# A change to a kernel

A Trainium2 kernel in raw Bass for eight cores. Each change is traced through the code before it is run; then its result is given, and at the end why.

## The inputs

The reference program's inputs, by name, type and shape, before any split over the cores:

~~~text
x: float32 [16, 128, 256]
ctx_512: float32 [16, 128, 64]
L0_xattn_Wc: float32 [256, 256]
L0_xattn_bc: float32 [256]
L0_ffn_gate_w: float32 [8, 256]
L0_ffn_w1: float32 [8, 256, 176]
L0_ffn_w3: float32 [8, 256, 176]
L0_ffn_w2: float32 [8, 176, 256]
L0_ffn_sw1: float32 [256, 352]
L0_ffn_sw3: float32 [256, 352]
L0_ffn_sw2: float32 [352, 256]
L1_ffn_router_w: float32 [256, 32]
L1_ffn_router_bias: float32 [32]
L1_ffn_w_gate: float32 [32, 256, 128]
L1_ffn_w_up: float32 [32, 256, 128]
L1_ffn_w_down: float32 [32, 128, 256]
L1_ffn_sw_gate: float32 [256, 256]
L1_ffn_sw_up: float32 [256, 256]
L1_ffn_sw_down: float32 [256, 256]
L2_xattn_Wq: float32 [256, 256]
L2_xattn_Wkv_expand: float32 [512, 64]
L2_xattn_Wout: float32 [256, 256]
L2_ffn_w_gate_up: float32 [2048, 256]
L2_ffn_w_proj: float32 [256, 1024]
L3_ffn_gate_w: float32 [8, 256]
L3_ffn_gate_bias: float32 [8]
L3_ffn_shared_gw: float32 [704, 256]
L3_ffn_shared_dw: float32 [256, 352]
L3_ffn_up_w: float32 [8, 352, 256]
L3_ffn_down_w: float32 [8, 256, 176]
~~~

## The kernel

This version passes the check below. Parts that the changes do not touch are left out, as marked.

~~~python
from collections import namedtuple
from contextlib import ExitStack
import numpy as np
import concourse.bass as bass
from concourse import mybir
from concourse.alu_op_type import AluOpType as ALU
F32 = mybir.dt.float32
F32R = mybir.dt.float32r
BF16 = mybir.dt.bfloat16
ACT = mybir.ActivationFunctionType
AX = mybir.AxisListType.X
CORES = 8
P = 128
NT = 2
T = NT * P
D = 256
KD = D // P
CD = 64
UNITS = 2 * NT
# ... lines 20 to 25 left out
STRIP = 32
class Attention:
    def __init__(self, name, index, d, ng, own_kv, src, to_x, stats, keys, step):
        self.name, self.index, self.d, self.ng, self.slot = name, index, d, ng, P // ng
        self.own_kv = own_kv
# ... lines 31 to 36 left out
ATT = {
# ... lines 38 to 65 left out
def with_quant(stages, chunks, start):
# ... lines 67 to 69 left out
    at = [start + round(j * (len(stages) - 1 - start) / n) for j in range(n)]
    res = []
    for i, e in enumerate(stages):
        res.append(e)
        for j in range(n):
            if at[j] == i:
                res += [(q, chunks[j - late], 0) for q, late in (("Qk", 2), ("Qs", 1), ("Qa", 0), ("Qg", 0))
                        if 0 <= j - late < len(chunks)]
    return res
N_GU = KD * 2 * 8 * P
TQ_G = 64
TQ_C = 512
N_TQ = (N_GU + 8 * D) // TQ_C
# ... lines 83 to 89 stand in the diff
         "A2": with_quant(order(2), range(BEFORE_A2, N_TQ), 0), "A3": with_others(order(4), [("H", i, 0) for i in F3_EARLY], 8, 12)}
TURNED = {a: [e[:2] for e in ORDER[a] if e[0] in ("T", "R", "O", "Qs")] for a in ORDER}
EI = 176
SHARED = 2 * EI
# ... lines 94 to 98 left out
W_UP, W_DOWN, W_C = KD * P, 2 * KD * P, 2 * KD * P + D
# ... lines 100 to 102 left out
F0 = Experts(NB8, 0, 0, 1, 0)
F1 = Experts(NB32, NB8, NB8, 3, 1)
# ... lines 105 to 112 left out
RAW, RING = 4, 8
HELD = 6
DOWN_BEHIND = 3
LAG = 2
# ... lines 117 to 122 left out
    between, after, downs = [], [], []
# ... lines 124 to 139 left out
BETWEEN, AFTER, DOWNS = blocks_of_step(NB8)
# ... lines 141 to 144 left out
def weighed(f):
    return f in (F0, F3)
LIN_N = {"gate0": 8, "wc": 256, "router1": 32, "wq": 256, "wkv": 512, "wout": 256, "gate3": 8}
LIN_K = {k: 1 if k == "wkv" else KD for k in LIN_N}
LIN_AT = {k: sum(LIN_N[j] * LIN_K[j] for j in list(LIN_N)[:i]) for i, k in enumerate(LIN_N)}
LW_C = sum(LIN_N[k] * LIN_K[k] for k in LIN_N)
LW_PARTS = (slice(0, LIN_AT["router1"]), slice(LIN_AT["router1"], LW_C))
TURNS = ["wc", "F0", "F1", "wq", "wout", "F2", "F3"]
TURN_LN = {"F0": 1, "F1": 3, "wq": 4, "F2": 5, "F3": 7}
PRODUCTS = ["wc", "F0", "F1", "wq", "wout", "F3"]
ROUTER = {"F0": "gate0", "F1": "router1", "F3": "gate3"}
FIRST_TILE_EARLY = ("F1", "F3")
KEYS1_AT = 9
# ... lines 158 to 165 stand in the diff
    "ln_xn ln_t ln_hi ln_lo ln_mm ln_out wcb "
    "re wgt wts wtt wtk sel sw "
    "kx kt k2 vu kv_t kv_hi kv_lo kv_mm kv_out ku_hi ku ku_t k2own "
    "axn qh qhi qlo tq q1 f mx rq q2 st ex pv ot tb rd on o qpad "
    "w0 w1 w2 w3 d0 d1 d2 d3 d4 d5 d6 d7 whi wlo gate gu sil mul wb ah al dn y ones sq ss ms rms acc half xhalf "
# ... lines 171 to 179 stand in the diff
def build(nc, x, ctx, lw, bias_c, bias_r, bias_g, wb, qw, out):
    stack = ExitStack()
    with stack:
        def sb(name, shape, dt=F32, where=stack):
            return where.enter_context(nc.sbuf_tensor(name, shape, dt))
        X = sb("X", [P, NT, D])
        CTX = sb("CTX", [P, NT, CD])
        XN = sb("XN", [P, NT, D])
        AO = sb("AO", [P, NT, D])
        XT = sb("XT", [P, 2, KD, T], F32R)
        LW = sb("LW", [P, 2, LW_C], F32R)
        WS = sb("WS", [P, RAW, W_DOWN])
        WH = sb("WH", [P, RING, W_DOWN], F32R)
        WL = sb("WL", [P, RING, W_DOWN], F32R)
        WD = sb("WD", [P, RING, D])
        IDENT = sb("IDENT", [P, P])
        GROUP = sb("GROUP", [P, P], BF16)
        IDENTR = sb("IDENTR", [P, P], F32R)
# ... lines 198 to 223 left out
        KS1 = {"A1": sb("KS1_A1", [P, UNITS, 4 * P], F32R)}
        VU = {"A1": sb("VU_A1", [P, UNITS, 4, STRIP])}
        WQ = sb("WQ", [P, N_GU + NBQ * D], F32R)
        KU = sb("KU", [P, 2, BANK], F32R)
        KK = sb("KK", [P, NT, D])
        KX = KU[:, 0]
        XTC = KU[0:CD, 1].rearrange("p (h t) -> p h t", h=2)
        with ExitStack() as first_keys:
            KS1["A0"] = sb("KS1_A0", [P, UNITS, 2 * P], F32R, first_keys)
            VU["A0"] = sb("VU_A0", [P, UNITS, 2, STRIP], F32, first_keys)
        KS2 = sb("KS2", [P, UNITS, 4, 2, P], F32R)
        VU["A2"] = sb("VU_A2", [P, UNITS, 8, STRIP])
# ... lines 236 to 250 left out
        B = [stack.enter_context(nc.psum_tensor(f"B{i}", [P, BANK], F32)) for i in range(8)]
        S = Semaphores(*(stack.enter_context(nc.semaphore(n)) for n in SEMAPHORES))
# ... lines 253 to 256 left out
        def turn_at(name):
            return NT * TURNS.index(name)
        def turn_bank(name, t):
            return B[(6 if name in FFN else 0) + t]
        def xn_at(name):
            return NT * list(TURN_LN).index(name)
        def mm_at(name):
            return sum(1 if p in FFN else NT for p in PRODUCTS[:PRODUCTS.index(name)])
        def out_at(name):
            return sum(NT for p in PRODUCTS[:PRODUCTS.index(name)] if p not in FFN)
# ... lines 267 to 270 left out
        def tokens(t):
            return bass.ts(t, P)
        def slots(view, a):
            return view.rearrange("p (j g s) -> p j g s", j=4, g=a.ng)
        def heads(view, a):
            return view.rearrange("p (g j d) -> p j g d", g=a.ng, j=4)
# ... lines 277 to 295 stand in the diff
        @block.sync
        def _(sp):
            sp.dma_start(X[:, 0], x[0]).then_inc(S.ld_x0, 16)
            sp.dma_start(CTX[:], ctx.rearrange("b p d -> p b d")).then_inc(S.ld_c, 16)
# ... lines 300 to 304 left out
            def down_weights(idx):
                if idx >= RING:
                    sp.wait_ge(S.dn, step_of(idx - RING) + 1)
                sp.dma_start(WD[:, idx % RING], wb[idx][:, W_DOWN:]).then_inc(DSEM[idx % RING], 16)
            def quant_load(c):
                ge(sp, S.q_g, c - 1)
                sp.dma_start(QA[:, c % 2], qw[:, bass.ts(c, TQ_C)]).then_inc((S.ld_q0, S.ld_q1)[c % 2], 16)
# ... lines 312 to 347 left out
        def _(pool):
# ... lines 349 to 368 left out
            def zero_keys(name):
                nc.gpsimd.memset(KS1[name][:].bitcast(F32), 0.0).then_inc(S.pad, 1)
                const(nc.gpsimd.memset(VU[name][:], 0.0))
            def values(name):
# ... lines 373 to 376 left out
                nc.gpsimd.tensor_copy(VU[name][:, :, :, 0:a.d], of_ctx).then_inc(S.vu, 1)
            def own_values_zero():
                a = ATT["A2"]
                const(nc.gpsimd.memset(VU["A2"][:], 0.0))
                nc.gpsimd.memset(VU["A2"][:, :, :, a.d:a.d + 1], 1.0).then_inc(S.vu, 1)
# ... lines 382 to 385 left out
            def housekeeping(i):
                if i == HOUSE_AT:
                    pool.wait_ge(S.o, UNITS)
# ... lines 389 to 396 left out
            def own_keys(n):
                a, b, u, k = ATT["A2"], n // 2, n % 2, n % 2
                src, dst = heads(KK[:, b, bass.ts(u, P)], a), slots(KU[:, k], a)
                if n == 0:
                    pool.wait_ge(S.kt, 2)
                    pool.wait_ge(S.kv_mm, NT)
                    nc.gpsimd.memset(KU[:].bitcast(F32), -1.0).then_inc(S.pad, 1)
                    pool.wait_ge(S.pad, 4)
                pool.wait_ge(S.kv_out, b + 1)
# ... lines 406 to 409 left out
                nc.gpsimd.tensor_tensor(dst[:, :, :, 2 * a.d:3 * a.d], src, dst[:, :, :, 0:a.d].bitcast(F32),
                                        ALU.subtract).then_inc(S.ku, 1)
            def query_pads(a):
# ... lines 413 to 415 left out
                last.then_inc(S.qpad, 1)
            def split_low(idx):
                pool.wait_ge(S.whi, idx + 1)
                for half in range(2):
                    cols = bass.ts(half, W_UP)
                    last = nc.gpsimd.tensor_tensor(WL[:, idx % RING, cols], WS[:, idx % RAW, cols],
                                                   WH[:, idx % RING, cols].bitcast(F32), ALU.subtract)
                last.then_inc(S.wlo, 1)
            def linear_low(part):
                pool.wait_ge(S.lwh, part + 1)
                cols = LW_PARTS[part]
                nc.gpsimd.tensor_tensor(LW[:, 1, cols], LWRAW[:, cols], LW[:, 0, cols].bitcast(F32), ALU.subtract).then_inc(S.lwl, 1)
# ... lines 428 to 442 left out
            def quant(stage, c):
                k = c % 2
                if stage == "Qd":
                    pool.wait_ge(S.q_s, c + 1)
                    nc.gpsimd.tensor_tensor(QD[:, k], QS[:, k], QU[:, k], ALU.subtract).then_inc(S.q_d, 1)
                if stage == "Qr":
                    pool.wait_ge(S.q_d, c + 1)
                    nc.gpsimd.tensor_tensor(QS[:, k], QU[:, k], QD[:, k], ALU.add).then_inc(S.q_r, 1)
            def beside_attention(a):
                for stage, n, _ in ORDER[a]:
# ... lines 453 to 457 left out
                    if (a, stage, n) == ("A1", "O", 1):
                        root(3, 0)
            def group_ones():
                nc.gpsimd.memset(GROUP[:], 0.0).then_inc(S.group, 1)
                for g in range(P // TQ_G):
                    pool.wait_ge(S.group, g + 1)
                    nc.gpsimd.memset(GROUP[bass.ts(g, TQ_G), bass.ts(g, TQ_G)], 1.0).then_inc(S.group, 1)
                pool.wait_ge(S.group, 1 + P // TQ_G)
            def experts(f):
                for i in range(f.n):
                    for b in downs_of_step(f, i - 1):
                        if f.w + b + RING < NW:
                            split_low(f.w + b + RING)
# ... lines 471 to 478 stand in the diff
            query_pads(ATT["A0"])
            zero_keys("A0")
            for t in range(NT):
                root(0, t)
            values("A0")
# ... lines 484 to 487 left out
            pool.wait_ge(S.qh, UNITS)
            for t in range(NT):
                nc.gpsimd.tensor_tensor(X[:, t], X[:, t], BC[:], ALU.add).then_inc(S.wcb, 1)
            zero_keys("A1")
            values("A1")
# ... lines 493 to 495 left out
            pool.wait_ge(S.ln_xn, xn_at("F0") + NT)
# ... lines 497 to 528 left out
        def _(act):
            def split_high(idx):
                act.wait_ge(WSEM[idx % RAW], 16 * (idx // RAW + 1))
                if idx >= RING:
                    act.wait_ge(S.dn, step_of(idx - RING) + 1)
                nc.scalar.copy(WH[:, idx % RING], WS[:, idx % RAW]).then_inc(S.whi, 1)
            def linear_high(part):
                act.wait_ge(S.ld_lw, 16)
                nc.scalar.copy(LW[:, 0, LW_PARTS[part]], LWRAW[:, LW_PARTS[part]]).then_inc(S.lwh, 1)
# ... lines 538 to 552 left out
            def rounded_mask(n):
                act.wait_ge(S.mask, 2)
                nc.scalar.copy((MQ, MK)[n][:], (KK, AO)[n][:].rearrange("p t d -> p (t d)")).then_inc(S.mask, 1)
            def high(name):
                for t in range(NT):
                    act.wait_ge(S.ln_t, turn_at(name) + t + 1)
                    nc.scalar.copy(XT[:, 0, :, tokens(t)], turn_bank(name, t)[:, 0:D].rearrange("p (c q) -> p c q", c=KD)).then_inc(S.ln_hi, 1)
            def query_high(a, xbase, n):
                b, u = n // 2, n % 2
                if n == 0:
                    act.wait_ge(S.qpad, a.index + 1)
# ... lines 564 to 566 left out
                else:
                    act.wait_ge(S.ln_out, out_at("wq") + b + 1)
                    src = AO[:, b, bass.ts(u, P)]
                nc.scalar.copy(slots(QX[:, n], a)[:, :, :, 2 * a.d:3 * a.d], heads(src, a)).then_inc(S.qhi, 1)
            def quant(stage, c):
                k = c % 2
                if stage == "Qa":
                    act.wait_ge((S.ld_q0, S.ld_q1)[k], 16 * (c // 2 + 1))
                    ge(act, S.q_m, c - 1)
                    ge(act, S.q_r, c - 1)
                    nc.scalar.activation(QU[:, k], QA[:, k], ACT.Abs).then_inc(S.q_a, 1)
                if stage == "Qg":
                    ge(act, S.q_out, c - 1)
                    nc.scalar.activation(QG[:, k], QA[:, k], ACT.Sign).then_inc(S.q_g, 1)
            def attention(a, xbase=None):
# ... lines 582 to 584 left out
                for stage, n, s in ORDER[a.name]:
                    u0, q0 = a.unit + n, a.step + n * a.ng
                    if stage == "T":
# ... lines 588 to 590 left out
                        nc.scalar.copy(QXT1[:, n % 2], B[4 + TURNED[a.name].index(("T", n)) % 2][:]).then_inc(S.q1, 1)
                        if n + 1 < UNITS:
                            query_high(a, xbase, n + 1)
                    if stage == "R":
# ... lines 595 to 597 left out
                        nc.scalar.copy(QXT2[:, n % 2], B[4 + TURNED[a.name].index(("R", n)) % 2][:]).then_inc(S.q2, 1)
# ... lines 599 to 602 left out
                    if stage == "P" and s == a.ng - 1:
# ... lines 604 to 606 left out
                        nc.scalar.copy(OT[:, n % 2, 0:a.ng * P], B[6 + n % 2][:, 0:a.ng * P]).then_inc(S.ot, 1)
                    quant(stage, n)
# ... lines 609 to 612 left out
            def exponentials(f):
                if f is F0:
                    act.wait_ge(S.re, 1)
                    nc.scalar.activation(R8[1][:], R8[0][:], ACT.Exp).then_inc(S.ep, 1)
                else:
                    act.wait_ge(S.ln_mm, mm_at("F1" if f is F1 else "F3") + 1)
                    n = 32 if f is F1 else 8
                    of_all = router_bank("F1" if f is F1 else "F3")[:, 0:NT * n].rearrange("p (t n) -> p t n", t=NT)
                    nc.scalar.activation((RT if f is F1 else R8)[0][:], of_all, ACT.Exp, scale=-1.0).then_inc(S.ep, 1)
# ... lines 622 to 635 stand in the diff
                    act.wait_ge(S.pad, 3)
                    a = ATT["A2"]
                    for g in range(a.ng):
                        row = slice(g * a.slot, (g + 1) * a.slot)
                        last = nc.scalar.copy(KS2[row, n, :, g], B[7][row].rearrange("p (j k) -> p j k", j=4))
                    last.then_inc(S.k2own, 1)
            def experts(f):
                def silu(i):
                    n = f.step + i
                    act.wait_ge(S.gate, n + 1)
                    ge(act, S.mul, n - 2)
                    nc.scalar.activation(SIL[:, n % 3], B[n % 2][:, 0:T], ACT.Silu).then_inc(S.sil, 1)
                def hidden_high(i):
# ... lines 649 to 653 left out
                    nc.scalar.copy(AH[:, n % 3], AV[:, n % HELD]).then_inc(S.ah, 1)
                def token_weights():
                    turned = 1 if f is F0 else 2
                    act.wait_ge(S.wtt, turned)
                    nc.scalar.copy(WT[:], B[4][:, 0:T]).then_inc(S.wtk, 1)
# ... lines 659 to 682 left out
            nc.scalar.copy(IDENTR[:], IDENT[:]).then_inc(S.ident, 1)
# ... lines 684 to 709 left out
        def _(dve):
# ... lines 711 to 722 left out
            def normalise(k, t, cols, signal):
                dve.wait_ge(S.rs, NT * k + t + 1)
                nc.vector.tensor_scalar(XN[:, t, cols], X[:, t, cols], MV[:, t, 0:1], RS[:, t:t + 1],
                                        ALU.subtract, ALU.mult).then_inc(signal, 1)
            def keys(name):
                a, j = ATT[name], key_index(name)
                kx = KX.rearrange("p (c s) -> p c s", s=a.slot)
                of_ctx = CTX[:].rearrange("p b (c d) -> p (b c) d", d=a.d)
                dve.wait_ge(S.ld_c, 16)
                ge(dve, S.kt, j)
# ... lines 733 to 735 left out
                nc.vector.tensor_tensor(kx[:, :, 2 * a.d:3 * a.d], of_ctx, kx[:, :, 0:a.d].bitcast(F32),
                                        ALU.subtract).then_inc(S.kx, 1)
            def turn(name):
                if name in TURN_LN and name not in FIRST_TILE_EARLY:
                    for t in range(NT):
                        normalise(TURN_LN[name], t, slice(0, D), S.ln_xn)
# ... lines 742 to 758 stand in the diff
                    dve.wait_ge(S.ln_out, out_at(name) + t + 1)
                    stats(stats_of, t)
            def largest(v, k):
                most = R8[4]
# ... lines 763 to 780 left out
            def route_of_8(f, part):
                r0, r1, r5 = R8[0][:], R8[1][:], R8[5][:]
                soft = f is F0
                if part == 0 and soft:
                    dve.wait_ge(S.ln_mm, mm_at("F0") + 1)
                    of_all = B[5][:, 0:NT * 8].rearrange("p (t n) -> p t n", t=NT)
                    link(nc.vector.tensor_reduce(R1[:], of_all, AX, ALU.max))
                    nc.vector.tensor_tensor(r0, of_all, R1[:].unsqueeze(2).to_broadcast([P, NT, 8]), ALU.subtract).then_inc(S.re, 1)
# ... lines 789 to 805 left out
            def weights_in_two(v, at, n):
                high, low = WTS[:, :, at:at + n], WTS[:, :, HALF_E + at:HALF_E + at + n]
                link(nc.vector.tensor_copy(high, v))
                nc.vector.tensor_tensor(low, v, high.bitcast(F32), ALU.subtract).then_inc(S.wgt, 1)
# ... lines 810 to 839 left out
            def queries(a, n):
                b, cols = n // 2, bass.ts(n % 2, P)
                qx = slots(QX[:, n], a)
                if a.src == "x":
                    normalise(a.stats, b, cols, S.axn)
                    src = heads(XN[:, b, cols], a)
                    nc.vector.tensor_scalar(qx[:, :, :, 0:a.d], heads(X[:, b, cols], a), MV[:, b, 0:1], RS[:, b:b + 1],
                                            ALU.subtract, ALU.mult).then_inc(S.qh, 1)
                else:
                    src = heads(AO[:, b, cols], a)
                    dve.wait_ge(S.ln_out, out_at("wq") + b + 1)
                    nc.vector.tensor_copy(qx[:, :, :, 0:a.d], src).then_inc(S.qh, 1)
                dve.wait_ge(S.qh, a.unit + n + 1)
                nc.vector.tensor_tensor(qx[:, :, :, a.d:2 * a.d], src, qx[:, :, :, 0:a.d].bitcast(F32),
                                        ALU.subtract).then_inc(S.qlo, 1)
            def quant(stage, c, bank=None, by_dve=False):
                k = c % 2
                if stage == "Qs":
                    dve.wait_ge(S.q_sum, c + 1)
                    ge(dve, S.q_k, c - 1)
                    nc.vector.tensor_scalar(QS[:, k], bank[:], 1.0 / TQ_G, 1e-8, ALU.mult, ALU.max).then_inc(S.q_s, 1)
                if stage == "Qd":
                    if by_dve:
                        dve.wait_ge(S.q_s, c + 1)
                        nc.vector.tensor_tensor(QD[:, k], QS[:, k], QU[:, k], ALU.subtract).then_inc(S.q_d, 1)
                    dve.wait_ge(S.q_d, c + 1)
                    ge(dve, S.q_out, c - 1)
                    nc.vector.tensor_tensor(QM[:, k], QD[:, k], QU[:, k], ALU.is_lt).then_inc(S.q_m, 1)
                if stage == "Qr":
                    if by_dve:
                        nc.vector.tensor_tensor(QS[:, k], QU[:, k], QD[:, k], ALU.add).then_inc(S.q_r, 1)
                    dve.wait_ge(S.q_r, c + 1)
                    dve.wait_ge(S.q_m, c + 1)
                    nc.vector.tensor_tensor(QM[:, k], QM[:, k], QS[:, k], ALU.mult).then_inc(S.q_k, 1)
                if stage == "Qo":
                    dve.wait_ge(S.q_k, c + 1)
# ... lines 876 to 884 stand in the diff
                for stage, n, s in ORDER[a.name]:
                    u0, q0 = a.unit + n, a.step + n * a.ng
                    if stage == "F":
                        dve.wait_ge(S.f, q0 + s + 1)
# ... lines 889 to 893 left out
                        if n < 2 and s == a.ng - 1:
                            queries(a, n + 2)
                    if stage == "O":
                        b, cols = n // 2, bass.ts(n % 2, P)
# ... lines 898 to 902 left out
                        got = bank[:, 0:a.ng * P].rearrange("p (g j c) -> p g j c", g=a.ng, j=4)
                        rd = RD[:, n % 2, 0:4 * a.ng].rearrange("p (g j) -> p g j", j=4)
                        nc.vector.reciprocal(rd, got[:, :, :, a.d]).then_inc(S.rd, 1)
                        dve.wait_ge(S.rd, u0 + 1)
                        dst = ON[:, n % 2] if a.to_x else AO[:, b, cols]
                        done = nc.vector.tensor_tensor(dst.rearrange("p (g j d) -> p g j d", g=a.ng, j=4), got[:, :, :, 0:a.d],
# ... lines 909 to 914 left out
                        if a.to_x and n % 2:
                            dve.wait_ge(S.o, u0 + 1)
                            stats(to_stats, b)
                    if stage == "Qs":
                        quant("Qs", n, B[4 + TURNED[a.name].index(("Qs", n)) % 2])
                    if stage == "Qk":
                        for part in ("Qd", "Qr", "Qo"):
# ... lines 922 to 928 stand in the diff
                    dve.wait_ge(S.gu, n + 1)
                    dve.wait_ge(S.sil, n + 1)
                    ge(dve, S.dn, n - HELD + 1)
                    nc.vector.tensor_tensor(AV[:, n % HELD], B[2 + n % 2][:, 0:T], SIL[:, n % 3], ALU.mult).then_inc(S.mul, 1)
                def weigh(i):
# ... lines 934 to 936 left out
                    nc.vector.tensor_tensor(AV[:, n % HELD], B[4][:, 0:T], AV[:, n % HELD], ALU.mult).then_inc(S.sw, 1)
                def low(i):
                    n = f.step + i
                    dve.wait_ge(S.ah, i + 1)
                    ge(dve, S.dn, n - 2)
                    nc.vector.tensor_tensor(AL[:, n % 3], AV[:, n % HELD], AH[:, n % 3].bitcast(F32), ALU.subtract).then_inc(S.al, 1)
                def add(i):
                    n = f.step + i
                    dve.wait_ge(S.dn, n + 1)
                    ge(dve, S.y, i)
# ... lines 947 to 953 stand in the diff
                            last = nc.vector.scalar_tensor_tensor(out=X[:, t], in0=got, scalar=WGT[:, t, i - 2:i - 1],
                                                                  in1=X[:, t], op0=ALU.mult, op1=ALU.add)
                    last.then_inc(S.y, 1)
                def route(part):
                    if f is F1:
# ... lines 959 to 964 left out
                for i in range(f.n):
                    late = [b for b in BETWEEN[i] if b < i] if weighed(f) else []
                    for b in late:
                        weigh(b)
                    mul(i)
                    if weighed(f):
                        for b in BETWEEN[i] + AFTER[i]:
                            if b not in late:
# ... lines 973 to 977 left out
                    if f is F1:
                        if i < 4:
                            route(i + 2)
                        if i >= LAG + 1:
                            add(i - LAG - 1)
                        if i == KEYS2_AT:
# ... lines 984 to 992 stand in the diff
                    add(f.n - LAG - 1)
                    dve.wait_ge(S.y, f.n - LAG)
                    for t in range(NT):
                        for i in range(f.n - LAG, f.n):
                            dve.wait_ge(S.dn, f.step + i + 1)
                            last = nc.vector.scalar_tensor_tensor(out=X[:, t], in0=down_bank(i)[:, bass.ts(t, D)],
                                                                  scalar=WGT[:, t, i - 2:i - 1], in1=X[:, t], op0=ALU.mult, op1=ALU.add)
# ... lines 1000 to 1005 stand in the diff
                if f is F2:
                    dve.wait_ge(S.ss, f.n)
                    for t in range(NT):
                        nc.vector.tensor_scalar(R1[:, t:t + 1], B[4 + t][:, 0:1], 1.0 / (f.n * P), RMS_EPS,
                                                ALU.mult, ALU.add).then_inc(S.ms, 1)
                finish(f, 0, to_stats)
            def finish(f, t, to_stats):
                at = NT * (F0, F2, F3).index(f) + t
                if t:
                    dve.wait_ge(S.dn, f.step + f.n)
                else:
                    dve.wait_ge(S.half, at // NT + 1)
                if f is F2:
                    dve.wait_ge(S.rms, t + 1)
                    done = nc.vector.scalar_tensor_tensor(out=X[:, t], in0=B[6 + t][:, 0:D], scalar=RI[:, t:t + 1],
# ... lines 1021 to 1024 left out
                if to_stats:
                    dve.wait_ge(S.acc, at + 1)
                    stats(to_stats, t)
            nc.vector.memset(XT[:, 0].bitcast(F32), 1.0)
            nc.vector.memset(ONES[:], 1.0).then_inc(S.ones, 1)
            for t in range(NT):
                dve.wait_ge((S.ld_x0, S.ld_x1)[t], 16)
                stats(0, t)
                if t == 0:
                    keys("A0")
            attention(ATT["A0"])
            turn("wc")
            product("wc", 1)
            turn("F0")
            experts(F0, 2)
# ... lines 1040 to 1047 stand in the diff
            turn("F2")
            experts(F2, 6)
            attention(ATT["A3"], 7, F2)
            turn("F3")
# ... lines 1052 to 1054 left out
        def _(pe):
            def three(res, l_hi, l_lo, r_hi, r_lo, first=True, last=True):
                nc.tensor.matmul(res, l_hi, r_hi, start=first, stop=False)
                nc.tensor.matmul(res, l_hi, r_lo, start=False, stop=False)
                return nc.tensor.matmul(res, l_lo, r_hi, start=False, stop=last)
            def keep_clock(n, bank, by, of):
                for _ in range(n):
                    nc.tensor.matmul(bank[:, 0:of.shape[1]], by, of, start=True, stop=True)
            def keys(name, bank):
                j = key_index(name)
                pe.wait_ge(S.kx, j + 1)
# ... lines 1066 to 1073 stand in the diff
                        pe.wait_ge(S.ln_xn, xn_at(name) + t + 1)
                        src = XN
                    else:
                        a = ATT["A0" if name == "wc" else "A2"]
                        pe.wait_ge(S.o, a.unit + 2 * t + 2)
                        src = AO
                    for c in range(KD):
                        last = nc.tensor.transpose(turn_bank(name, t)[:, tokens(c)], src[:, t, tokens(c)], IDENT[:])
                    last.then_inc(S.ln_t, 1)
                    if t == 0 and name in FIRST_TILE_EARLY:
                        keep_clock(IDLE_TURN[name], B[1], IDENTR[:], KS1["A1"][:, 0])
                        router(name, 0)
                    elif name in FFN and (t == 0 or name == "F2"):
                        keep_clock(2, B[1], IDENTR[:], KS1["A0" if name == "F0" else "A1"][:, 0])
            def router(name, *tiles):
                n, at = LIN_N[ROUTER[name]], LIN_AT[ROUTER[name]]
                if name == "F1":
                    pe.wait_ge(S.lwl, len(LW_PARTS))
                for t in tiles:
                    res = router_bank(name)[:, bass.ts(t, n)]
                    for part in range(2):
                        pe.wait_ge((S.ln_hi, S.ln_lo)[part], turn_at(name) + t + 1)
                        for c in range(KD):
                            x, w = XT[:, part, c, tokens(t)], bass.ds(at + c * n, n)
                            last = nc.tensor.matmul(res, x, LW[:, 0, w], start=part == t == c == 0,
                                                    stop=part == 1 and c == KD - 1, skip_group_check=True)
                            if part == 0:
# ... lines 1101 to 1110 stand in the diff
                        w = bass.ds(LIN_AT[name] + c * n, n)
                        last = three(res, XT[:, 0, c, tokens(t)], XT[:, 1, c, tokens(t)], LW[:, 0, w], LW[:, 1, w],
                                     c == 0, c == KD - 1)
                    last.then_inc(S.ln_mm, 1)
            def quant(c, bank):
                pe.wait_ge(S.group, 1 + P // TQ_G)
                pe.wait_ge(S.q_a, c + 1)
                nc.tensor.matmul(bank[:], GROUP[:], QU[:, c % 2], start=True, stop=True).then_inc(S.q_sum, 1)
            def attention(a):
                def turned(stage, n):
                    k = TURNED[a.name].index((stage, n))
# ... lines 1122 to 1124 left out
                def queries(stage, n, signal):
                    bank = turned(stage, n)
                    for j in range(4):
                        last = nc.tensor.transpose(bank[:, tokens(j)], QX[:, n, tokens(j)].bitcast(F32), IDENT[:])
                    last.then_inc(signal, 1)
# ... lines 1130 to 1162 left out
                pe.wait_ge(S.k2, a.keys == "A1" and 2 or 1)
                pe.wait_ge(S.vu, {"A0": 1, "A1": 2, "A2": 3}[a.keys])
                for stage, n, s in ORDER[a.name]:
                    if stage == "T":
                        pe.wait_ge(S.qlo, a.unit + n + 1)
                        pe.wait_ge(S.qhi, a.unit + n + 1)
                        queries("T", n, S.tq)
                    elif stage == "F":
                        for_maxima(n, s)
                    elif stage == "R":
                        pe.wait_ge(S.mx, a.step + (n + 1) * a.ng)
                        queries("R", n, S.rq)
                    elif stage == "S":
                        pe.wait_ge(S.q2, a.unit + n + 1)
                        if a.own_kv:
                            pe.wait_ge(S.k2own, n + 1)
                        scores(n, s)
                    elif stage == "P":
                        values(n, s)
# ... lines 1182 to 1188 stand in the diff
                            keep_clock(IDLE_LAST, B[1], IDENTR[:], KS1["A1" if a.index else "A0"][:, 0])
                        pe.wait_ge(S.ot, a.unit + n + 1)
                        for g in range(a.ng):
                            last = nc.tensor.transpose(bank[:, tokens(g)], OT[:, n % 2, tokens(g)], IDENT[:])
                        last.then_inc(S.tb, 1)
# ... lines 1194 to 1214 stand in the diff
            def experts(name):
                f = FFN[name]
                def gate_up(i):
                    n = f.step + i
                    if f is F2:
                        pe.wait_ge(S.q_out, N_TQ)
                    else:
                        pe.wait_ge(*low_done(f.w + i))
                        k = (f.w + i) % RING
                    ge(pe, S.sil, n - 1)
                    if i == 0 and f is not F2:
                        router(name, *range(name in FIRST_TILE_EARLY, NT))
                    for bank, side, signal in ((B[n % 2], 0, S.gate), (B[2 + n % 2], 1, S.gu)):
# ... lines 1228 to 1234 left out
                        for part in range(2):
                            if i == 0 and side == 0:
                                pe.wait_ge((S.ln_hi, S.ln_lo)[part], turn_at(name) + NT)
                            for c in range(KD):
                                x, first, final = XT[:, part, c], part == 0 and c == 0, part == 1 and c == KD - 1
# ... lines 1240 to 1243 left out
                                at = bass.ds(side * W_UP + c * P, P)
# ... lines 1245 to 1253 left out
                def weights_to_units(i):
                    if i == 2:
                        pe.wait_ge(S.wtk, 1 if f is F0 else 2)
                        pe.wait_ge(S.sel, 1)
                    ge(pe, S.sw, routed_at(f, i))
                    nc.tensor.matmul(B[4][:, 0:T], SEL8[:, bass.ts(i, P)], WT[:], start=True, stop=True).then_inc(S.wb, 1)
                def down(i):
                    n = f.step + i
                    if f is F2:
                        pe.wait_ge(S.al, i + 1)
                        w = WQ[:, bass.ds(N_GU + i * D, D)]
                        for t in range(NT):
                            res = B[6 + t][:, 0:D]
                            nc.tensor.matmul(res, AH[:, n % 3, tokens(t)], w, start=i == 0, stop=False)
                            last = nc.tensor.matmul(res, AL[:, n % 3, tokens(t)], w, start=False, stop=i == f.n - 1)
                        last.then_inc(S.dn, 1)
                        return
                    if f is not F1 and i >= 2:
                        pe.wait_ge(S.sw, routed_at(f, i) + 1)
                    else:
                        pe.wait_ge(S.mul, n + 1)
# ... lines 1275 to 1285 stand in the diff
                def squares(i):
                    pe.wait_ge(S.sq, i + 1)
                    for t in range(NT):
                        last = nc.tensor.matmul(B[4 + t][:, 0:2], SQ[:, i % 2, tokens(t)], ONES[:], start=i == 0, stop=i == f.n - 1)
                    last.then_inc(S.ss, 1)
                def last_downs():
                    for t in range(NT):
                        for i in range(f.n - 1 - LAG, f.n):
                            n = f.step + i
                            if f is F2:
# ... lines 1296 to 1298 left out
                                w, res = WQ[:, bass.ds(N_GU + i * D, D)], B[6 + t][:, 0:D]
                                nc.tensor.matmul(res, AH[:, n % 3, tokens(t)], w, start=False, stop=False)
                                last = nc.tensor.matmul(res, AL[:, n % 3, tokens(t)], w, start=False, stop=i == f.n - 1)
                            else:
                                idx = f.w + i
                                if t == 0:
                                    pe.wait_ge(S.sw, routed_at(f, i) + 1)
                                    pe.wait_ge(DSEM[idx % RING], 16 * (idx // RING + 1))
# ... lines 1307 to 1314 left out
                behind = LAG + 1 if f is F2 else LAG
                for i in range(f.n + behind):
# ... lines 1317 to 1327 left out
                    elif i >= behind:
                        squares(i - behind)
                        down(i - behind)
                    if weighed(f) and i == TURN_AT:
                        weights_turned()
                    if f is F0 and i == KEYS1_AT:
                        ge(pe, S.q_s, sum(1 for j in QUANT_AT[F0][0] if j + 1 < KEYS1_AT))
                        keys("A1", B[5])
                    for stage, c in quant_stages(f, i):
                        if stage == "Qs":
                            if f is F0 and i >= KEYS1_AT:
                                pe.wait_ge(S.k2, 2)
                            elif f is F0:
# ... lines 1341 to 1349 stand in the diff
            of_ones = XT[:, 0].rearrange("p c t -> p (c t)")
            keep_clock(IDLE_START, B[1], XT[:, 0, 0, 0:P], of_ones)
            pe.wait_ge(S.ident, 2)
            keys("A0", B[0])
            keep_clock(IDLE_KEYS, B[1], XT[:, 0, 0, 0:P], of_ones)
            attention(ATT["A0"])
            turn("wc")
            product("wc")
            turn("F0")
            experts("F0")
            keep_clock(IDLE_ATT["A1"], B[1], IDENTR[:], KS1["A1"][:, 0])
# ... lines 1361 to 1368 stand in the diff
            product("wout")
            turn("F2")
            experts("F2")
            keep_clock(IDLE_ATT["A3"], B[1], IDENTR[:], KS1["A1"][:, 0])
            attention(ATT["A3"])
            turn("F3")
# ... lines 1375 to 1377 left out
def _blocks(gate, up, down):
    n = -(-gate.shape[1] // P)
    res = np.zeros((n, P, W_C), np.float32)
    def padded(w):
        full = np.zeros((n * P, D), np.float32)
        full[:w.shape[0]] = w
        return full
    for at, w in ((0, gate), (W_UP, up)):
# ... lines 1386 to 1426 left out
~~~

## The check

Each version is built for the chip and then run in the instruction-level simulator with its race detector on. The run must end, and the outputs must be finite and agree with the reference within bounds. A version can fail by a data race, a semaphore race, a deadlock, NaN or inf, wrong values, a read of memory that it has not written, or a refusal by the build. The simulator fills memory that was never written with NaN and refuses most reads of bytes that still belong to an earlier tile. The race detector takes semaphore waits and drains, with what follows from them, as order. Queue order serves between TensorE's matmuls and transposes, except in the row-tile case below; on another engine it does not order a compute instruction's write after an earlier compute instruction's read, whatever the distance. It also counts as data races, when nothing orders them, two engines on one PSUM bank and 32-partition quadrant, reads included; two matmuls from different row tiles of one tiling mode into one bank and quadrant; and two Pool instructions in which different Q7 cores both read or both write the same 16 partitions, the cores being counted from each operand's start partition. A wait on an engine's compute instruction covers its earlier compute instructions. Most reads of SBUF or PSUM bytes last written under another tensor's name are refused, padding included.

## Change 1, to the kernel above

~~~diff
--- before.py
+++ after.py
@@ -83,7 +83,7 @@
 SPLIT_IN_A0, SPLIT_IN_WC = 4, 6
 F1_EARLY, F3_EARLY = range(19, 22), range(53, 56)
 H_START, H_EVERY = 11, 3
-TQ_F0, TQ_A1, TQ_F1 = 3, 2, 5
+TQ_F0, TQ_A1, TQ_F1 = 3, 0, 7
 BEFORE_A2 = TQ_F0 + TQ_A1 + TQ_F1
 ORDER = {"A0": with_others(order(2), [("H", i, 0) for i in range(SPLIT_IN_A0)] + [("L", 0, 0)], H_START, H_EVERY),
          "A1": with_others(with_quant(order(4), range(TQ_F0, TQ_F0 + TQ_A1), 4), [("H", i, 0) for i in F1_EARLY], 18, 12),
@@ -158,8 +158,7 @@
 HOUSE_AT = 5
 MASKS_AT = (10, 12)
 KEYS2_AT = 4
-KEYS2_UNITS = range(KEYS2_AT + 5, KEYS2_AT + 5 + 3 * UNITS, 3)
-DOWN_BANKS = 3
+KEYS2_UNITS = range(KEYS2_AT + 4, KEYS2_AT + 4 + 3 * UNITS, 3)
 SEMAPHORES = (
     "ld_x0 ld_x1 ld_c ld_b ld_lw st_out0 st_out1 const ident mask pad lwh lwl chain "
     "bn ag ve rs ep "
@@ -171,9 +170,8 @@
     "ld_q0 ld_q1 group q_a q_g q_sum q_s q_d q_m q_r q_k q_out"
 ).split()
 Semaphores = namedtuple("Semaphores", SEMAPHORES)
-QUANT_AT = {F0: (range(3, 3 + 3 * TQ_F0, 3), 0), F1: ((9, 13, 16, 19, 22)[:TQ_F1], TQ_F0 + TQ_A1)}
+QUANT_AT = {F0: (range(3, 3 + 3 * TQ_F0, 3), 0), F1: ((7, 11, 15, 19, 23, 26, 29), TQ_F0 + TQ_A1)}
 QUANT_STEPS = (("Qa", 0), ("Qg", 1), ("Qs", 1), ("Qd", 2), ("Qr", 3), ("Qo", 4))
-BEHIND_POOL = ("Qd", "Qr", "Qo")
 def ge(eng, semaphore, value):
     if value > 0:
         eng.wait_ge(semaphore, value)
@@ -277,19 +275,15 @@
         def turned_before(a, k):
             stage, n = TURNED[a.name][k - 2]
             return {"T": S.q1, "R": S.q2, "O": S.o, "Qs": S.q_s}[stage], (0 if stage == "Qs" else a.unit) + n + 1
-        def quant_stages(f, i, behind=0):
+        def quant_stages(f, i):
             if f not in QUANT_AT:
                 return []
             steps, first = QUANT_AT[f]
-            at = [(stage, i - late - (behind if stage in BEHIND_POOL else 0)) for stage, late in QUANT_STEPS]
-            return [(stage, first + steps.index(j)) for stage, j in at if j in steps]
-        def quant_before(i):
-            steps, first = QUANT_AT[F1]
-            return first + sum(1 for j in steps if j + 1 < i)
+            return [(stage, first + steps.index(i - late)) for stage, late in QUANT_STEPS if i - late in steps]
         def router_bank(name):
             return B[3 if name in FIRST_TILE_EARLY else 5]
         def down_bank(i):
-            return B[4 + i % DOWN_BANKS]
+            return B[4 + i % 2]
         def key_index(name):
             return {"A0": 0, "A1": 1}[name]
         block = stack.enter_context(nc.Block())
@@ -471,8 +465,6 @@
                     if f is F0:
                         housekeeping(i)
                     if f is F1:
-                        for stage, c in quant_stages(f, i):
-                            quant(stage, c)
                         if i in KEYS2_UNITS:
                             own_keys(KEYS2_UNITS.index(i))
             identity()
@@ -622,14 +614,15 @@
             def own_keys(at):
                 if at == 0:
                     act.wait_ge(S.kv_t, 1)
-                    nc.scalar.copy(XTC[:, 0], B[7][0:CD, 0:T]).then_inc(S.kv_hi, 1)
-                if at in (3, 5):
-                    a, t = ATT["A2"], at // 2 - 1
+                    nc.scalar.copy(XTC[:, 0], B[6][0:CD, 0:T]).then_inc(S.kv_hi, 1)
+                if at == 3:
+                    a = ATT["A2"]
                     act.wait_ge(S.vu, 3)
-                    act.wait_ge(S.kv_mm, t + 1)
-                    of_v = B[7][:, D:].rearrange("p (u h d) -> p u h d", u=2, d=a.d)
-                    nc.scalar.copy(VU["A2"][:, 2 * t:2 * t + 2, :, 0:a.d], of_v)
-                    nc.scalar.copy(KK[:, t], B[7][:, 0:D]).then_inc(S.kv_out, 1)
+                    for t in range(NT):
+                        act.wait_ge(S.kv_mm, t + 1)
+                        of_v = B[6 + t][:, D:].rearrange("p (u h d) -> p u h d", u=2, d=a.d)
+                        nc.scalar.copy(VU["A2"][:, 2 * t:2 * t + 2, :, 0:a.d], of_v)
+                        nc.scalar.copy(KK[:, t], B[6 + t][:, 0:D]).then_inc(S.kv_out, 1)
                 if at + KEYS2_AT - 4 in KEYS2_UNITS:
                     n = KEYS2_UNITS.index(at + KEYS2_AT - 4)
                     act.wait_ge(S.ku_t, n + 1)
@@ -742,17 +735,19 @@
                 for t in range(NT):
                     if name in FIRST_TILE_EARLY and t:
                         normalise(TURN_LN[name], t, slice(0, D), S.ln_xn)
-                    dve.wait_ge(S.ln_hi, turn_at(name) + t + 1)
-                    hi = XT[:, 0, :, tokens(t)]
-                    nc.vector.tensor_tensor(XT[:, 1, :, tokens(t)], turn_bank(name, t)[:, 0:D].rearrange("p (c q) -> p c q", c=KD),
-                                            hi.bitcast(F32), ALU.subtract).then_inc(S.ln_lo, 1)
+                    low_part(name, t)
+            def low_part(name, t):
+                dve.wait_ge(S.ln_hi, turn_at(name) + t + 1)
+                hi = XT[:, 0, :, tokens(t)]
+                nc.vector.tensor_tensor(XT[:, 1, :, tokens(t)], turn_bank(name, t)[:, 0:D].rearrange("p (c q) -> p c q", c=KD),
+                                        hi.bitcast(F32), ALU.subtract).then_inc(S.ln_lo, 1)
+            def query_source(t):
+                dve.wait_ge(S.ln_mm, mm_at("wq") + t + 1)
+                nc.vector.tensor_copy(AO[:, t], B[2 + t][:, 0:D]).then_inc(S.ln_out, 1)
             def product(name, stats_of=None):
                 for t in range(NT):
                     dve.wait_ge(S.ln_mm, mm_at(name) + t + 1)
                     got = B[2 + t][:, 0:D]
-                    if name == "wq":
-                        nc.vector.tensor_copy(AO[:, t], got).then_inc(S.ln_out, 1)
-                        continue
                     if name == "wc":
                         dve.wait_ge(S.wcb, t + 1)
                     nc.vector.tensor_tensor(X[:, t], got, X[:, t], ALU.add).then_inc(S.ln_out, 1)
@@ -876,9 +871,10 @@
                     dve.wait_ge(S.q_g, c + 1)
                     nc.vector.tensor_tensor(WQ[:, bass.ts(c, TQ_C)], QM[:, k], QG[:, k], ALU.mult).then_inc(S.q_out, 1)
             def attention(a, to_stats=None, before=None):
-                dve.wait_ge(S.qpad, a.index + 1)
-                for n in range(2):
-                    queries(a, n)
+                if not a.own_kv:
+                    dve.wait_ge(S.qpad, a.index + 1)
+                    for n in range(2):
+                        queries(a, n)
                 if before is not None:
                     finish(before, 1, a.stats)
                 on = a.index // 2 * UNITS
@@ -922,7 +918,7 @@
                             quant(part, n)
             def own_keys():
                 dve.wait_ge(S.kv_hi, 1)
-                nc.vector.tensor_tensor(XTC[:, 1], B[7][0:CD, 0:T], XTC[:, 0].bitcast(F32), ALU.subtract).then_inc(S.kv_lo, 1)
+                nc.vector.tensor_tensor(XTC[:, 1], B[6][0:CD, 0:T], XTC[:, 0].bitcast(F32), ALU.subtract).then_inc(S.kv_lo, 1)
             def experts(f, to_stats=None):
                 def mul(i):
                     n = f.step + i
@@ -947,7 +943,7 @@
                     if i == 2:
                         dve.wait_ge(S.wgt, f.route + 1)
                     for t in range(NT):
-                        got = B[4 + i % DOWN_BANKS][:, bass.ts(t, D)]
+                        got = B[4 + n % 2][:, bass.ts(t, D)]
                         if i < 2:
                             last = nc.vector.tensor_tensor(X[:, t], got, X[:, t], ALU.add)
                         else:
@@ -984,9 +980,9 @@
                             own_keys()
                     if f is F0 and i == KEYS1_AT - 1:
                         keys("A1")
-                    for stage, c in quant_stages(f, i, 1 if f is F1 else 0):
+                    for stage, c in quant_stages(f, i):
                         if stage in ("Qs", "Qd", "Qr", "Qo"):
-                            quant(stage, c, B[5 if f is F0 else 7], f is F0)
+                            quant(stage, c, B[5 if f is F0 else 6], True)
                 if f is F2:
                     low(f.n - 1)
                 if f is F1:
@@ -1000,6 +996,8 @@
                             if i < f.n - 1:
                                 link(last)
                         last.then_inc(S.xhalf, 1)
+                        if t:
+                            normalise(to_stats, 0, slice(0, D), S.ln_xn)
                         dve.wait_ge(S.xhalf, t + 1)
                         stats(to_stats, t)
                     return
@@ -1040,8 +1038,14 @@
             attention(ATT["A1"], 3, F0)
             turn("F1")
             experts(F1, 4)
-            turn("wq")
-            product("wq")
+            low_part("wq", 0)
+            normalise(TURN_LN["wq"], 1, slice(0, D), S.ln_xn)
+            query_source(0)
+            dve.wait_ge(S.qpad, ATT["A2"].index + 1)
+            queries(ATT["A2"], 0)
+            low_part("wq", 1)
+            queries(ATT["A2"], 1)
+            query_source(1)
             attention(ATT["A2"])
             turn("wout")
             product("wout", 5)
@@ -1066,8 +1070,8 @@
                 for n in range(UNITS):
                     last = nc.tensor.transpose(bank[:, tokens(n)], KX[:, tokens(n)].bitcast(F32), IDENT[:])
                 last.then_inc(S.kt, 1)
-            def turn(name):
-                for t in range(NT):
+            def turn(name, *tiles):
+                for t in tiles or range(NT):
                     if name not in FIRST_TILE_EARLY and t == (name in ("wc", "wout")):
                         keep_clock(IDLE_TURN[name], B[1] if name in FFN or name == "wq" else B[3], IDENTR[:], KS1["A0" if name in ("wc", "F0") else "A1"][:, 0])
                     if name in TURN_LN:
@@ -1101,10 +1105,10 @@
                                 nc.tensor.matmul(res, x, LW[:, 1, w], start=False, stop=False, skip_group_check=True)
                 if t == NT - 1:
                     last.then_inc(S.ln_mm, 1)
-            def product(name):
+            def product(name, *tiles):
                 pe.wait_ge(S.lwl, 1 if name == "wc" else len(LW_PARTS))
                 n = LIN_N[name]
-                for t in range(NT):
+                for t in tiles or range(NT):
                     pe.wait_ge(S.ln_lo, turn_at(name) + t + 1)
                     res = B[2 + t][:, 0:n]
                     for c in range(KD):
@@ -1182,7 +1186,7 @@
                     elif stage == "Qs":
                         quant(n, turned("Qs", n))
                     elif stage == "K":
-                        keep_clock(n, B[3], IDENTR[:], KS1["A1" if a.index else "A0"][:, 0])
+                        keep_clock(n, B[6 if a.own_kv else 3], IDENTR[:], KS1["A1" if a.index else "A0"][:, 0])
                     elif stage == "O":
                         bank = turned("O", n)
                         if n == UNITS - 1:
@@ -1194,21 +1198,19 @@
             def own_keys(at):
                 if at == 0:
                     for t in range(NT):
-                        last = nc.tensor.transpose(B[7][0:CD, tokens(t)], CTX[:, t], IDENT[:])
+                        last = nc.tensor.transpose(B[6][0:CD, tokens(t)], CTX[:, t], IDENT[:])
                     last.then_inc(S.kv_t, 1)
-                if at in (2, 4):
-                    t = at // 2 - 1
+                if at == 2:
                     pe.wait_ge(S.kv_lo, 1)
-                    ge(pe, S.kv_out, t)
                     w = bass.ds(LIN_AT["wkv"], LIN_N["wkv"])
-                    three(B[7][:], XTC[:, 0, tokens(t)], XTC[:, 1, tokens(t)], LW[0:CD, 0, w],
-                          LW[0:CD, 1, w]).then_inc(S.kv_mm, 1)
+                    for t in range(NT):
+                        three(B[6 + t][:], XTC[:, 0, tokens(t)], XTC[:, 1, tokens(t)], LW[0:CD, 0, w],
+                              LW[0:CD, 1, w]).then_inc(S.kv_mm, 1)
                 if at + KEYS2_AT - 3 in KEYS2_UNITS:
                     n = KEYS2_UNITS.index(at + KEYS2_AT - 3)
                     pe.wait_ge(S.ku, n + 1)
                     pe.wait_ge(S.kv_out, NT)
                     ge(pe, S.k2own, n)
-                    ge(pe, S.q_s, quant_before(at + KEYS2_AT))
                     for j in range(4):
                         last = nc.tensor.transpose(B[7][:, tokens(j)], KU[:, n % 2, tokens(j)].bitcast(F32), IDENT[:])
                     last.then_inc(S.ku_t, 1)
@@ -1275,11 +1277,11 @@
                     idx = f.w + i
                     pe.wait_ge(DSEM[idx % RING], 16 * (idx // RING + 1))
                     if f is F1:
-                        ge(pe, S.y, i - DOWN_BANKS + 1)
+                        ge(pe, S.y, i - 1)
                     for t in range(NT):
                         hidden = AV[:, n % HELD, tokens(t)]
                         if f is F1:
-                            last = nc.tensor.matmul(B[4 + i % DOWN_BANKS][:, bass.ts(t, D)], hidden, WD[:, idx % RING], start=True, stop=True)
+                            last = nc.tensor.matmul(B[4 + n % 2][:, bass.ts(t, D)], hidden, WD[:, idx % RING], start=True, stop=True)
                         else:
                             last = nc.tensor.matmul(B[6 + t][:, 0:D], hidden, WD[:, idx % RING], start=i == 0, stop=i == f.n - 1)
                     last.then_inc(S.dn, 1)
@@ -1341,9 +1343,8 @@
                                 pe.wait_ge(S.re, 1)
                             else:
                                 pe.wait_ge(S.kv_out, NT)
-                                ge(pe, S.k2own, sum(1 for u in KEYS2_UNITS if u + 3 < i))
                             ge(pe, S.q_s, c)
-                            quant(c, B[5 if f is F0 else 7])
+                            quant(c, B[5 if f is F0 else 6])
                     if f is F1:
                         own_keys(i - KEYS2_AT)
             pe.wait_ge(S.ones, 1)
@@ -1361,8 +1362,9 @@
             attention(ATT["A1"])
             turn("F1")
             experts("F1")
-            turn("wq")
-            product("wq")
+            for t in range(NT):
+                turn("wq", t)
+                product("wq", t)
             pe.wait_ge(S.mask, 4)
             attention(ATT["A2"])
             turn("wout")
~~~

### Trace

1. The diff, hunk by hunk.
 - TQ_A1 2→0 and TQ_F1 5→7.
 - KEYS2_UNITS starts at 8 instead of 9. DOWN_BANKS goes.
 - QUANT_AT[F1] becomes steps 7, 11, 15, 19, 23, 26, 29. BEHIND_POOL, `behind` and `quant_before` go.
 - `down_bank` becomes B[4 + i % 2].
 - Pool drops its F1 quant stages; DVE takes them with `by_dve=True`, in bank B[6].
 - ACT, DVE and PE own_keys: the context turn moves to B[6]; the two kv products go to B[6 + t], read together at `at == 3`.
 - DVE: `low_part` and `query_source` are split out; the A2 queries 0 and 1 move ahead of attention; `normalise(4, 0)` moves into the F1 tail.
 - PE: turn and product take tiles; "K" in A2 writes B[6]; the q_s and k2own waits around B[7] go; `ge(S.y, i - 1)`.

2. Chunk counts. N_GU = 2·2·8·128 = 4096, plus 8·256 = 2048, over 512 gives N_TQ = 12. BEFORE_A2 = 3+0+7 = 10, as before (3+2+5). F1 takes chunks 3..9, A2 takes 10 and 11. An empty range in `with_quant` puts nothing in the list, because `0 <= j - late < len(chunks)` is false. The line that sets n is left out, but `range(n)` guards the division.

3. Do writer and readers of the down banks agree? PE and `add` use B[4 + n % 2] with n = f.step + i; the tail reads `down_bank(i)` = B[4 + i % 2]. They agree only if F1.step is even. F1 has NB8 as its step. The definition of NB8 is left out, but F1_EARLY = 19..21 splits, inside A1, blocks whose ring predecessors 11..13 must already be down in F0. (2·176 + 8·176)/128 = 13.75 gives 14 blocks, which fits. With step 14, i = 32 gives n = 46: B[4] both ways; i = 33 gives B[5]. This agrees.

4. Reuse of two down banks. down(i) waits S.y ≥ i−1, so adds 0..i−2 are complete; add(i−2) is the last reader of that bank. i = 2 waits 1, i = 17 waits 16. With F3_EARLY ending at 55 = 47+8, F1.n is 34: down(33) waits y ≥ 32. DVE's loop reaches add(30) at step 33, then `add(f.n - LAG - 1)` is add(31), making y = 32 before the tail needs dn of 33. No cycle.

5. B[6] in F1. At entry it is the turn bank of tile 0; gate_up(0) waits ln_hi and ln_lo for NT tiles, so its readers are done. At step 4 PE turns CTX into B[6]; ACT reads (kv_hi), then DVE reads after kv_hi (kv_lo). At step 6 PE waits kv_lo, then writes B[6] and B[7], bumping kv_mm twice. At step 7 ACT waits kv_mm t+1 and reads each; B[7] being written while B[6] is read is a different bank. The first quant matmul into B[6] comes at step 8 (7+1) after `pe.wait_ge(S.kv_out, NT)`. Each later one waits q_s ≥ c, which is DVE's read of the previous chunk. Closed.

6. B[7]. With quant gone from it, are the dropped waits still needed? Key transposes at steps 11, 14, 17, 20 wait ku, kv_out 2 and k2own n. ACT copies at 12, 15, 18, 21. After the second kv product and its reads (step 5), no other F1 user of B[7] remains in the printed lines. The XTC bytes in KU are overwritten by Pool only after kv_mm ≥ 2, so the products have read them.

7. Quant on DVE. Same-engine order on DVE needs a wait or an explicit drain. For c = 5 (k = 1), QD was read by chunk 3's is_lt and add; DVE passed `wait_ge(S.q_m, 4)` and `wait_ge(S.q_r, 4)` in chunk 3's Qr. The QS write waits q_k ≥ 4, after the final multiply. The add into QS follows `wait_ge(S.q_d, c + 1)`, so the QD subtraction that reads QS is done. QM waits q_out c−1. QU is rewritten by ACT after q_m and q_r c−1. The last chunk starts at 29, Qo at 33 < 34: all stages run. Chunk 10 passes to Pool after q_s ≥ 11, which covers DVE's earlier work, so q_d and q_r have ordered producers.

8. Can the steps lock? DVE Qs at step 8 waits q_sum; PE step 8 waits kv_out from ACT step 7, which needs vu 3 and kv_mm from PE step 6. These run backwards in steps only. The SP lines that place the quant loads are left out, so their order among the weight loads cannot be checked.

9. The wq passage. The tail at t = 1 runs `normalise(4, 0)`, waiting rs ≥ 9, which follows from stats(4, 0) at t = 0; X tile 0 is covered by xhalf. PE turn 0 waits ln_xn 5, writes B[0]; ACT high; DVE low_part 0; then PE product 0 into B[2] while DVE does normalise(4, 1). PE turn 1 writes B[1], and ACT high 1 follows. DVE copies B[2] to AO (ln_out 3), does queries 0 with qpad ≥ 3, low_part 1, queries 1, then query_source(1) from B[3]. PE product 1 waits ln_lo for tile 1. Each wait is met by something already issued. Queries 0 and 1 both use b = 0, so ln_out 3 suffices; queries 2 and 3 need 4, which query_source(1) gives before attention.

10. Does A2 on PE overrun query_source(1)? PE may turn units 0 and 1 after qlo, with DVE still reading B[3]. That is where the old K into B[3] would collide; K now goes to B[6], whose last reader was DVE's Qs at step 30, long before the ln_lo that PE waited on. The bank choice of `for_maxima` and the place of K are left out. B[1] as filler before attention and B[3] as filler inside it suggest maxima in B[0] and B[1]. Scores follow mx, which DVE signals after the B[3] read. Low_part 1's read of B[1] is covered by product 1's ln_lo wait. The Trainium skill's PSUM page makes a collision per bank and quadrant, so B[6] against B[3] is safe.

11. Operands: all moved DVE subtractions take at most one PSUM input, as that page requires; Pool touches no PSUM.

12. Forecast: no printed line leads to a fault. The riskiest new access is PE entering A2 while DVE still reads B[3]; `B[6 if a.own_kv else 3]` and the mx chain close it as far as shown. What remains is unseen: maxima banks, K's position and SP's loads. A pass is expected, with a bank race in A2 as the next possibility.

Verdict before the run: it passes the check (chance of passing: 77 in 100).

### Result

The version passed the check.

## Why change 1 passed

A near version failed with a data race:

~~~text
PsumBankConflict: PSUM bank conflict (core 0): DVE READ(B3) and the earlier PE WRITE(B3) both use PSUM bank 3, partitions 0-31, and nothing orders them: the earlier instruction is PE instruction #1111 and engine DVE is only synchronized with PE instructions through #1104.
Prior Instruction I-4446 :  PE Matmult out=[dt.float32@B3_set:[[512, 128], [1, 512]]] in=[dt.float32r@KS1_A1_set:[[2048, 128], [1, 512]], dt.float32r@IDENTR_set:[[128, 128], [1, 128]]] start_tensor_calc=True stop_tensor_calc=True tile_size=(128, 128) tile_position=(0, 0) 
[cut]
~~~

From that version to this one:

~~~diff
--- before.py
+++ after.py
@@ -1187,5 +1187,5 @@
                         quant(n, turned("Qs", n))
                     elif stage == "K":
-                        keep_clock(n, B[3], IDENTR[:], KS1["A1" if a.index else "A0"][:, 0])
+                        keep_clock(n, B[6 if a.own_kv else 3], IDENTR[:], KS1["A1" if a.index else "A0"][:, 0])
                     elif stage == "O":
                         bank = turned("O", n)
~~~

The place most easily broken is the start of A2. DVE now runs `query_source(1)`, which reads `B[2 + t]` with t = 1, that is B[3], after `queries(ATT["A2"], 0)`, `low_part("wq", 1)` and `queries(ATT["A2"], 1)`. PE can meanwhile pass product 1 and, once qlo and qhi allow, enter `attention(ATT["A2"])`. The filler there waits for nothing of its own.

The line that keeps it right is `keep_clock(n, B[6 if a.own_kv else 3], ...)`. The near version differs in that line alone and wrote B[3]. Its message names a DVE read of B3 against a PE matmul on B3 with IDENTR and KS1_A1 operands, the operands of that filler, with DVE synchronized only through an earlier PE instruction. DVE's ln_mm wait covers product 1, not a later filler, and nothing makes the filler wait for the ln_out of `query_source(1)`.

The rule comes from the message and the PSUM page: two engines on one bank and quadrant must be ordered. Before A2, B[6] was last read in F1, by DVE's final Qs at step 30; PE's product 1 waits on a later `low_part("wq", 1)`. In the kernel before the change, `product("wq")` issued both reads ahead of any A2 query on DVE, so a PE wait on qlo covered them.

On a chip. No chip run of this version is shown, and a pass in the simulator leaves that open.

The trace in hindsight. The forecast was right, and step 10 decided it: it named the B[3] read and the filler's move to B[6]. There is one omission. Step 5's "At entry it is the turn bank of tile 0" is true of B[6], and neither it nor step 6 mentions that B[7] is tile 1's turn bank; the same ln_hi and ln_lo waits in `gate_up` cover both, so nothing changes. Step 3 rests on the left-out NB8 (14 is inferred) and step 4 on F1.n (34 is inferred); step 8 on SP's unseen loads; step 10 guesses the maxima banks and K's place. The pass settles those doubts for the simulator.

To carry over. When reads of a PSUM bank are moved later on one engine, check every filler matmul that writes that bank without a wait on the moved read, not only the matmuls that carry results.
